# A change to a kernel

A Trainium2 kernel in raw Bass. Each change is traced through the code before it is run; then its result is given, and at the end why.

## The inputs

From the reference program:

~~~python
kernel_name = 'mk_conv_attn_hybrid_d4_conv_nhwc128_d0c0c3'
~~~

The reference program's inputs, by name, type and shape:

~~~text
x: float32 [4, 64, 64, 128]
L0_conv_w_in: float32 [128, 512]
L0_conv_conv_w: float32 [3, 3, 1, 256]
L0_conv_conv_b: float32 [256]
L0_conv_w_xproj: float32 [256, 40]
L0_conv_w_dt: float32 [8, 256]
L0_conv_b_dt: float32 [256]
L0_conv_A_log: float32 [256, 16]
L0_conv_D_param: float32 [256]
L0_conv_ln_w: float32 [256]
L0_conv_ln_b: float32 [256]
L0_conv_w_out: float32 [256, 128]
L1_conv_W_in: float32 [512, 128]
L1_conv_conv_w: float32 [256, 1, 3, 3]
L1_conv_conv_b: float32 [256]
L1_conv_x_proj_w: float32 [4, 40, 256]
L1_conv_dt_proj_w: float32 [4, 256, 8]
L1_conv_dt_proj_b: float32 [4, 256]
L1_conv_A_logs: float32 [1024, 16]
L1_conv_Ds: float32 [1024]
L1_conv_ln_w: float32 [256]
L1_conv_ln_b: float32 [256]
L1_conv_W_out: float32 [128, 256]
L2_attn_W1: float32 [256, 16]
L2_attn_b1: float32 [16]
L2_attn_w2: float32 [16, 1]
L2_attn_b2: float32 [1]
L2_ffn_gate_w: float32 [64, 128]
L2_ffn_gate_b: float32 [64]
L2_ffn_weight1: float32 [64, 129, 512]
L2_ffn_weight2: float32 [64, 513, 128]
L3_attn_Wq: float32 [128, 128]
L3_attn_bq: float32 [128]
L3_attn_Wk: float32 [128, 128]
L3_attn_bk: float32 [128]
L3_attn_Wv: float32 [128, 128]
L3_attn_bv: float32 [128]
L3_ffn_gate_w: float32 [64, 128]
L3_ffn_gate_b: float32 [64]
L3_ffn_weight1: float32 [64, 129, 512]
L3_ffn_weight2: float32 [64, 513, 128]
~~~

## The kernel

This version passes the check below. Parts that the changes do not touch are left out, as marked.

~~~python
import math
from contextlib import ExitStack
import concourse.bass as bass
from concourse import mybir
ALU = mybir.AluOpType
ACT = mybir.ActivationFunctionType
F32 = mybir.dt.float32
BF16 = mybir.dt.bfloat16
P = 128
L = 4096
W = 64
DI = 256
NS = 16
R = 8
T = 512
NCH = L // T
# ... lines 17 to 25 stand in the diff
NQ = NS // 2
NGR = DI // HP
# ... lines 28 to 33 left out
Y0, B0, M0 = 0, 2, 6
def program(nc, t, res, cdram, out, batches):
    ctx = ExitStack()
    def sb(name, shape, dt=F32):
        return ctx.enter_context(nc.sbuf_tensor(name, shape, dt))
    with ctx:
        ps = ctx.enter_context(nc.psum_tensor("ps", [P, 8, T], F32))
        counting = []
        def sem(name, credit=True):
            s = ctx.enter_context(nc.semaphore(name))
            if credit:
                counting.append(s)
            return s
        ds = bass.ds
        ident = sb("ident", [P, P])
        pair = sb("pair", [P, HP])
        anti = sb("anti", [P, HP])
# ... lines 51 to 54 left out
        eps = sb("eps", [P, 2])
        lay = []
        for n, kk in ((0, 1), (1, K)):
# ... lines 58 to 64 stand in the diff
        xT = sb("xT", [P, L])
        V = sb("V", [P, 2, L])
        ypad = sb("ypad", [P, 2, PW * PW])
# ... lines 68 to 75 stand in the diff
            starts[name] = total
            total += words
        def region(name, words, skipped=0):
            return arena[:, starts[name] + skipped:starts[name] + skipped + words]
        def whole(name):
            return region(name, sizes[name])
        D = whole("D").rearrange("p (n j t) -> p n j t", n=NS, j=4)
        wide = whole("wide").rearrange("p (a g t) -> p a g t", a=2, g=NGR)
        square = whole("Cs").rearrange("p (a h t) -> p a h t", a=2, h=2)
# ... lines 85 to 92 stand in the diff
        cr = whole("cr")
        BTs = whole("BTs").rearrange("p (a x) -> p a x", a=2)
        carry = whole("carry").rearrange("p (k x) -> p k x", k=K)
        f_bias = region("du", L // I8)
# ... lines 97 to 103 stand in the diff
        w1f, w1g = sb("w1f", [P, P]), sb("w1g", [P, P])
        b1c, w2c, b2c = sb("b1c", [P, 1]), sb("w2c", [P, 1]), sb("b2c", [P, 1])
        own = sb("own", [P, I8])
        w2pick = sb("w2pick", [P, 4, 32])
        before = sb("before", [P, T + 3 * P], BF16)
# ... lines 109 to 111 left out
        tanh = [region("D", PASS, i * PASS) for i in range(8)]
        scores = whole("duT")
        scoresT = region("G", 4 * T)
# ... lines 115 to 118 left out
        def in_g(*shape):
# ... lines 120 to 122 left out
            return v if len(shape) == 1 else v.rearrange("p (a b) -> p a b", a=shape[0])
        moe = [dict(gw=in_g(E64), gb=in_g(1), b1=in_g(4, E64), b2=in_g(P)) for _ in range(2)]
# ... lines 125 to 128 left out
        s_w = sem("weights_loaded", False)
        s_const = sem("constants_made", False)
        s_aexp = sem("decay_rates_made", False)
        bar = sem("stage_ended", False)
# ... lines 133 to 138 stand in the diff
            scan_sems.append(s)
            return s
        xp_done, cr_done = scan_sem("xproj_done"), scan_sem("c_b_ranks_copied")
        bt_ps, bt_done, c_sent = scan_sem("b_turned_psum"), scan_sem("b_turned"), scan_sem("c_in_dram")
        dt_done, ar_done = scan_sem("dt_done"), scan_sem("abs_relu_done")
# ... lines 144 to 149 left out
        g_done, ysum_done, evac = scan_sem("g_done"), scan_sem("ysum_done"), scan_sem("y_kept")
        carried = scan_sem("carry_saved")
        c_ready = [scan_sem(f"c_loaded{x}") for x in range(NCS)]
# ... lines 153 to 158 left out
        k_mu, k_yc, k_sq, k_var, k_rs = sem("mu_done"), sem("centred"), sem("squared"), sem("var_done"), sem("rstd")
        k_yn, k_yl, k_yg, k_op, k_res = sem("normed"), sem("affine"), sem("gated"), sem("out_proj"), sem("residual")
        l_mu, l_c, l_sq, l_var, l_rs, l_n = (sem("ln_mean"), sem("ln_centred"), sem("ln_squared"), sem("ln_var"),
# ... lines 162 to 185 left out
        def settled(e):
            e.sem_inc(waits_taken, 1)
# ... lines 188 to 192 left out
        def turned(v):
            return v[:, :, ::-1] if len(v.shape) == 3 else v[:, ::-1]
        def image(k, c):
            if k % 2 == 0:
                a = c * T if k == 0 else (NCH - 1) * T - c * T
                return Y[:, :, a:a + T].rearrange("p s (a b) -> p s a b", a=ROWS)
            a = c * ROWS if k == 1 else W - ROWS - c * ROWS
            return Y.rearrange("p s (h w) -> p s w h", w=W)[:, :, a:a + ROWS, :]
        def order(ly, k, c, h):
            if k % 2 == 0:
                return V[:, h, c * T:c * T + T]
            if ly == 0:
                return V[:, h, :].rearrange("p (h w) -> p w h", w=W)[:, c * ROWS:c * ROWS + ROWS, :]
            return V[:, h, :].rearrange("p (a g h w) -> p g a w h", a=4, g=4, h=16)[:, c // 2, 2 * (c % 2):2 * (c % 2) + 2]
# ... lines 207 to 217 left out
        def plan(ly):
            return [Step(ly, it) for it in range(ITS)]
        def coming(its, st, ahead):
            nx = its[st.it + ahead] if st.it + ahead < ITS else None
            return nx if nx and nx.opens else None
        def built(ly, its, st, n):
            if n >= 2:
                nx = its[st.it + 1] if st.it + 1 < ITS else None
                return (nx, n - 2) if nx and nx.opens else None
            return (st, n + NS - 2) if st.it and st.opens else None
        def by_pool(ly, p, n):
            return n % 2 == 1 if p == 0 else ly == 1 and n in (0, 1, 9, 13, 14, 15)
# ... lines 230 to 237 stand in the diff
            x = B0 + 2 * (i % 2)
            return ps[:, x:x + 2, :].rearrange("p a t -> p (a t)").rearrange("p (t u) -> p u t", u=2)
        class Pe:
            def __init__(s, e):
                s.e = e
            def xproj(s, ly, st, used):
                e, w = s.e, lay[ly]
                if used:
                    e.wait_ge(dut_done, used)
# ... lines 247 to 270 stand in the diff
                e.wait_ge(delta_done, prepped)
                for j in range(4):
                    for h in range(2):
                        m = e.transpose(ps[:, M0 + j // 2, (j % 2) * 2 * P + h * P:(j % 2) * 2 * P + h * P + P],
                                        du[:, h, j * P:j * P + P], ident[:, :])
                m.then_inc(dut_ps, 1)
            def inputs(s, ly, st, n):
# ... lines 278 to 288 left out
                for j in range(4):
                    for u in range(2):
                        g = 2 * h + u
                        for r in range(2):
                            at = 2 * HP * 2 * (1 - r) + HP * (3 - j) if st.turn_b else 2 * HP * 2 * r + HP * j
                            for x in range(2):
# ... lines 295 to 306 stand in the diff
                    for h in range(2):
                        y = ps[:, Y0 + h, :]
                        v = order(1, k, c, h)
                        if len(v.shape) == 4:
                            y = y.rearrange("p (a b c) -> p a b c", a=2, b=16)
                        e.matmul(y, skip[:, k, h, :], v, start=False, stop=False)
            def ysum(s, ly, st, n):
                e, i = s.e, st.it * NS + n
# ... lines 315 to 325 stand in the diff
                                 start=(q == 0), stop=(q == NQ - 1))
                m.then_inc(ysum_done, 1)
            def run(s, ly):
# ... lines 329 to 332 left out
                s.turn_du(its[0], 1)
                s.inputs(ly, its[0], 0)
# ... lines 335 to 340 stand in the diff
                    for n in range(NS):
                        if n + 1 < NS:
                            s.inputs(ly, st, n + 1)
                        elif nx:
# ... lines 345 to 362 stand in the diff
            def copy_rows(s, st):
                e, p = s.e, st.p
# ... lines 365 to 371 stand in the diff
                e.activation(BTs[:, p % 2, :], ps[:, M0, 0:4 * NS], ACT.Copy).then_inc(bt_done, 1)
            def diagonal(s, ly, st, n):
# ... lines 374 to 377 left out
                for x in range(4):
                    i = e.activation(D[:, n, x, :], anti[:, :] if st.turn_b else pair[:, :], ACT.Copy,
                                     scale=BTs[:, p % 2, NS * x + n:NS * x + n + 1])
                i.then_inc(d_act, 1)
# ... lines 382 to 394 stand in the diff
                e.activation(tmp[:, :, :], tmp[:, :, :], ACT.Exp, scale=-1.0).then_inc(ex_done, 1)
            def log(s, st):
# ... lines 397 to 399 left out
                e.activation(ps[:, M0:M0 + 2, :], tmp[:, :, :], ACT.Ln, bias=1.0)
            def square(s, st, turned_du):
# ... lines 402 to 404 left out
                e.activation(du[:, :, :], tmp[:, :, :], ACT.Square, scale=math.sqrt(0.5)).then_inc(lnsq_done, 1)
            def copy_du(s, st):
                e, it = s.e, st.it
                e.wait_ge(dut_ps, it + 1)
                if it >= 2:
# ... lines 410 to 421 stand in the diff
                    return
                e.wait_ge(scan_done, 2 * i + 2)
                x = 2 * (i % NHS)
                e.activation(carry[:, st.k, 2 * n:2 * n + 2], H[:, x:x + 2, T - 1], ACT.Copy).then_inc(carried, 1)
            def decays(s, ly, st, n):
# ... lines 427 to 430 left out
                for u in range(2):
                    j = it * TILES + 2 * n + u
                    if j >= NA:
                        e.wait_ge(scan_done, j - NA + 1)
                    g = 2 * h + u
                    d = wide[:, st.p % 2, g, :]
                    e.activation(decay[:, j % NA, :], turned(d) if st.turn_b else d, ACT.Exp,
                                 scale=w["na"][:, st.kw, g, q:q + 1]).then_inc(a_ready, 1)
            def run(s, ly):
# ... lines 440 to 457 left out
                for st in its:
                    nx = its[st.it + 1] if st.it + 1 < ITS else None
                    prep, late = coming(its, st, 2), coming(its, st, 1)
                    for n in range(NS):
                        if n + 2 < NS:
                            s.decays(ly, st, n + 2)
                        elif nx:
# ... lines 465 to 467 left out
                        elif ly == 0 and st.it:
                            s.keep_state(its[st.it - 1], NS - 1)
                        if late and n == 0:
                            s.abs_relu(ly, late, 1)
                        if late and n == 1:
                            s.copy_b(late)
                            s.exp(late)
                        if late and n == 2:
# ... lines 476 to 483 stand in the diff
                            s.copy_rows(prep)
                        if prep and n == 15:
                            s.abs_relu(ly, prep, 0)
# ... lines 487 to 494 stand in the diff
            def softplus_max(s, st):
                e, p = s.e, st.p
                e.wait_ge(w_done, p + 1)
                e.tensor_tensor(ps[:, M0:M0 + 2, :], ps[:, M0:M0 + 2, :], du[:, :, :], ALU.max).then_inc(mx_done, 1)
            def softplus_add(s, st):
                e, p = s.e, st.p
                e.wait_ge(mx_done, p + 1)
                e.tensor_tensor(delta[:, p % 2], ps[:, M0:M0 + 2, :], delta[:, p % 2], ALU.add).then_inc(delta_done, 1)
            def scan(s, ly, st, n, h):
# ... lines 504 to 508 left out
                if h == 0 and i >= NHS:
                    e.wait_ge(g_done, i - NHS + 1)
                    if s.saved(i - NHS):
                        e.wait_ge(carried, s.saved(i - NHS))
                first = zero[:, :]
                if st.c:
                    first = carry[:, st.k if ly == 0 else 0, 2 * n + h:2 * n + h + 1]
                e.tensor_tensor_scan(H[:, 2 * (i % NHS) + h, :], decay[:, j % NA, :], b_pair(i)[:, h, :], first,
                                     ALU.mult, ALU.add).then_inc(scan_done, 1)
# ... lines 518 to 520 left out
            def keep_state(s, ly, st, n):
                e, i = s.e, st.it * NS + n
                if st.last or ly == 0:
                    return
                e.wait_ge(scan_done, 2 * i + 2)
                x = 2 * (i % NHS)
                e.tensor_reduce(carry[:, 0, 2 * n:2 * n + 2], H[:, x:x + 2, T - 1:T],
                                axis=mybir.AxisListType.X, op=ALU.add).then_inc(carried, 1)
            def keep_y(s, st):
                e = s.e
                e.wait_ge(ysum_done, NS * (st.it + 1))
                y = ps[:, Y0:Y0 + 2, :]
                y = (turned(y) if st.back else y).rearrange("p s (a b) -> p s a b", a=ROWS)
                m = image(st.k, st.c)
                if st.k == 0:
                    e.tensor_copy(m, y).then_inc(evac, 1)
                else:
                    if st.it:
                        e.wait_ge(evac, st.it)
                    e.tensor_tensor(m, m, y, ALU.add).then_inc(evac, 1)
            def run(s, ly):
# ... lines 542 to 544 left out
                for st in its:
                    prep = coming(its, st, 1)
                    for n in range(NS):
                        s.scan(ly, st, n, 0)
                        if n:
# ... lines 550 to 564 stand in the diff
            def small(s, st):
                e, p = s.e, st.p
                e.wait_ge(lnsq_done, p + 1)
                e.tensor_tensor(du[:, :, :], tmp[:, :, :], du[:, :, :], ALU.subtract).then_inc(w_done, 1)
            def inputs(s, ly, st):
# ... lines 570 to 573 left out
                for h in range(2):
                    u = order(ly, st.k % 2, st.nat, h)
# ... lines 576 to 589 left out
            def diagonal(s, ly, st, n):
# ... lines 591 to 594 left out
                src = BTs[:, p % 2, n::NS].rearrange("p (j o) -> p j o", o=1).to_broadcast([P, 4, HP])
                mask = (anti if st.turn_b else pair)[:, :].rearrange("p (o t) -> p o t", o=1).to_broadcast([P, 4, HP])
                e.tensor_tensor(D[:, n], mask, src, ALU.mult).then_inc(d_pool, 1)
            def weigh(s, st, n):
                e, i = s.e, st.it * NS + n
                g = i // 2
                if n % 2 == 0:
                    e.wait_ge(c_ready[g % NCS], 32 * (g // NCS + 1))
                e.wait_ge(scan_done, 2 * i + 2)
                if i >= NGS:
                    e.wait_ge(ysum_done, i - NGS + 1)
                c = Cs[:, g % NCS:g % NCS + 1, :]
                c = turned(c) if st.turn_b else c
                e.tensor_tensor(G[:, 2 * (i % NGS):2 * (i % NGS) + 2, :], H[:, 2 * (i % NHS):2 * (i % NHS) + 2, :],
                                c.to_broadcast([P, 2, T]), ALU.mult).then_inc(g_done, 1)
# ... lines 610 to 629 left out
        class Sync:
            def __init__(s, e):
                s.e = e
            def send_c(s, ly, st):
                e, p = s.e, st.p
                e.wait_ge(cr_done, p + 1)
                if p >= 3:
# ... lines 637 to 643 stand in the diff
                    e.wait_ge(c_sent, 32 * (st.p + 1))
                if g >= NCS:
                    e.wait_ge(g_done, 2 * (g - NCS) + 2)
                x = g % NCS
                for u in range(2):
                    e.dma_start(Cs[HP * u:HP * u + HP, x, :], cdram[st.p % 3][2 * q + u:2 * q + u + 1, :].partition_broadcast(HP)).then_inc(c_ready[x], 16)
            def spread(s, ly, st):
                e, p = s.e, st.p
                e.wait_ge(delta_done, p + 1)
                if p >= 2:
                    e.wait_ge(scan_done, TILES * (st.it - (K if ly == 0 else 1)))
                for x in range(2):
                    for u in range(2):
                        e.dma_start(wide[HP * x:HP * x + HP, p % 2, u::2, :], delta[HP * u:HP * u + HP, p % 2, :, :]).then_inc(rep_done, 16)
# ... lines 658 to 677 left out
        def dve_front(e, ly, q):
# ... lines 679 to 706 left out
            for p in range(CP):
# ... lines 708 to 711 left out
                dst = acc[:, p % 2, :].rearrange("p (a b) -> p a b", a=16)
                for tap in range(9):
                    src = padv[:, 1, 16 * p + tap // 3:16 * p + tap // 3 + 16, tap % 3:tap % 3 + W]
# ... lines 715 to 756 left out
        def act_front(e, ly, q):
            w = lay[ly]
            e.wait_ge(gn_v, of(q, 2, 4))
            e.activation(gn[:, 6:7], gn[:, 4:5], ACT.Ln, bias=eps[:, 0:1]).then_inc(gn_a, 1)
            e.wait_ge(gn_a, of(q, 0, 2))
            e.activation(gn[:, 6:7], gn[:, 6:7], ACT.Exp, scale=-0.5).then_inc(gn_a, 1)
            e.wait_ge(border, of(q, 0, 1))
            for c in range(NCH):
                for h in range(2):
                    e.wait_ge(pr_done, of(q, 2 * c + h, 2 * NCH))
                    e.activation(padv[:, h, 1 + ROWS * c:1 + ROWS * c + ROWS, 1:1 + W],
                                 ps[:, 2 + 2 * (c % 2) + h, :].rearrange("p (a b) -> p a b", a=ROWS),
                                 ACT.Copy).then_inc(pad_done, 1)
            def silu(dst_h, row, rows, src, bias):
                if ly == 0:
                    e.activation(V[:, dst_h, row * W:(row + rows) * W], src, ACT.Silu, bias=bias).then_inc(silu_done, 1)
                else:
                    hg, wh = row // 16, row % 16
                    v = V[:, dst_h, hg * 1024:hg * 1024 + 1024].rearrange("p (g a b) -> p a g b", g=4, a=16)
                    e.activation(v[:, wh:wh + rows], src.rearrange("p (a g b) -> p a g b", a=rows, g=4),
                                 ACT.Silu, bias=bias).then_inc(silu_done, 1)
            for h, c in turns:
                if h == 0:
                    e.wait_ge(cv_done, of(q, c, NCH))
                    silu(0, ROWS * c, ROWS, ps[:, 6 + c % 2, :], w["cb"][:, 0:1])
                else:
                    e.wait_ge(cvd_done, of(q, 9 * c + 8, 9 * CP))
                    silu(1, 16 * c, 16, acc[:, c % 2, :], 0.0)
        def dve_back(e, ly, q):
# ... lines 786 to 791 stand in the diff
            def centre(c):
                e.wait_ge(k_mu, of(q, c, NCH))
                if c >= 2:
                    e.wait_ge(k_yn, of(q, 2 * (c - 2) + 1, 2 * NCH))
                for h in range(2):
                    e.tensor_tensor(yc[:, c % 2, h, :], Y[:, h, c * T:c * T + T], ps[:, c % 2, :], ALU.subtract).then_inc(k_yc, 1)
            def norm(c):
                e.wait_ge(k_rs, of(q, 2 * c + 1, 2 * NCH))
# ... lines 800 to 806 stand in the diff
                e.tensor_tensor(yn[:, c % 2], yn[:, c % 2], V[:, :, c * T:c * T + T], ALU.mult).then_inc(k_yg, 1)
            def add(c):
                e.wait_ge(k_op, of(q, c, NCH))
                e.tensor_tensor(xT[:, c * T:c * T + T], xT[:, c * T:c * T + T], ps[:, 4 + c % 2, :], ALU.add).then_inc(k_res, 1)
# ... lines 811 to 819 left out
        def pe_back(e, ly, q):
# ... lines 821 to 836 left out
            def var(c):
                e.wait_ge(k_sq, of(q, c, NCH))
                if c >= 2:
                    e.wait_ge(k_rs, of(q, 2 * (c - 2), 2 * NCH))
# ... lines 841 to 857 left out
        def act_back(e, ly, q):
# ... lines 859 to 863 left out
            settled(e)
            e.preload_act_table_set("natural_log_exp_and_others")
            def squared(c):
# ... lines 867 to 869 left out
                e.activation(square[:, c % 2], delta[:, c % 2], ACT.Square).then_inc(k_sq, 1)
            def rstd(c):
# ... lines 872 to 880 stand in the diff
                    e.activation(normed[:, c % 2, h, :], normed[:, c % 2, h, :], ACT.Identity, scale=w["lw"][:, h:h + 1],
                                 bias=w["lb"][:, h:h + 1]).then_inc(k_yl, 1)
# ... lines 883 to 889 left out
        def ln_pe(e, q, src):
            def mu(c):
                if c >= 2:
                    e.wait_ge(l_c, of(q, c - 2, NCH))
                e.matmul(ps[:, c % 2, :], mean128[:, :].to_broadcast([P, P]), src(c), start=True, stop=True).then_inc(l_mu, 1)
            def var(c):
                e.wait_ge(l_sq, of(q, c, NCH))
                if c >= 2:
                    e.wait_ge(l_rs, of(q, 2 * (c - 2), 2 * NCH))
                e.matmul(ps[:, 2 + c % 2, :], mean128[:, :].to_broadcast([P, P]), tmp[:, c % 2, :], start=True, stop=True).then_inc(l_var, 1)
# ... lines 900 to 904 left out
        def ln_act(e, q, dst):
            for i in range(NCH + 1):
                if i < NCH:
# ... lines 908 to 910 left out
                    e.activation(tmp[:, i % 2, :], dst(i), ACT.Square).then_inc(l_sq, 1)
                if i >= 1:
                    c = i - 1
# ... lines 914 to 922 stand in the diff
                    e.wait_ge(l_mu, of(q, i, NCH))
                    e.tensor_tensor(dst(i), src(i), ps[:, i % 2, :], ALU.subtract).then_inc(l_c, 1)
# ... lines 925 to 931 stand in the diff
        passes = [(J, off, min(PASS, J * T - off)) for J in range(1, JB + 1) for off in range(0, J * T, PASS)]
# ... lines 933 to 935 left out
        def walk(e, b, run):
            np_, nb_ = 0, 0
            for J in range(1, JB + 1):
                mine = [x for x in passes if x[0] == J]
                settled(e)
# ... lines 941 to 968 left out
        def pe_attn(e, b):
            ln_pe(e, b, cols(xT))
            for c in range(NCH):
                e.wait_ge(l_n, of(b, c, NCH))
# ... lines 973 to 1031 left out
        def act_attn(e, b):
# ... lines 1033 to 1044 left out
            def block_(J, r, blk, mine, prev):
# ... lines 1046 to 1049 left out
                for i, (off, N, p, bank) in enumerate(mine):
                    if i:
                        prev = (J, blk, mine[i - 1])
                    for u in range(4):
                        e.wait_ge(sc_mm, val(p, 4, u) - 2)
                        for c in range(4):
                            e.activation(tanh[(4 * u + c) % NT][:, 0:N], a_g[:, off:off + N], ACT.Tanh,
                                         bias=row_bias[:, 4 * c + u:4 * c + u + 1]).then_inc(th_done, 1)
                        if prev and u == 0:
                            exp(prev)
            def exp(prev):
# ... lines 1061 to 1063 left out
                e.activation(scores[:, 0:N], ps[:, 0:N // T, :].rearrange("p a t -> p (a t)"), ACT.Exp,
                             bias=b2c[:, :]).then_inc(e_done, 1)
# ... lines 1066 to 1107 left out
        B = batches
# ... lines 1109 to 1233 left out
        class ActTail:
            def norm(s, e, q, b):
                ln_act(e, q, cols(img(b)))
            def logits(s, e, f):
                for b in range(B):
                    for c in range(NCH):
# ... lines 1240 to 1242 left out
                        e.activation(logit[a:a + E64, b // 2, c * T:c * T + T], ps[a:a + E64, c % 2, :], ACT.Identity,
                                     bias=moe[f]["gb"][a:a + E64, :]).then_inc(lg_rdy, 1)
# ... lines 1245 to 1284 left out
            def attend(s, e, b):
# ... lines 1286 to 1290 left out
                for c in range(NCH):
# ... lines 1292 to 1294 left out
                    e.activation(tmp[:, c % 2, :], ps[:, c % 2, :], ACT.Identity, scale=kvs[:, NCH:NCH + 1],
                                 bias=kvs[:, NCH + 1:NCH + 2]).then_inc(q_out, 1)
# ... lines 1297 to 1380 left out
        class SyncTail(PoolTail):
            def experts(s, e, f):
                m = f + 2
                def load(g, u):
# ... lines 1385 to 1389 left out
                    e.dma_start(slots[2 * u + 1].rearrange("p (e h) -> p e h", e=EG),
                                t[f"u2_{m}"][ds(EG * g, EG), 0:HID, :].rearrange("e (p c) o -> p e (c o)", c=4)).then_inc(d_w2[u], 16)
# ... lines 1392 to 1394 left out
        def tail(e, x, load, store):
# ... lines 1396 to 1405 left out
            for f in range(2):
# ... lines 1407 to 1416 left out
                for b in range(B):
# ... lines 1418 to 1421 left out
                    if f == 0:
# ... lines 1423 to 1426 left out
                        store(res, b)
# ... lines 1428 to 1434 left out
        def _(e):
            n = 0
            for ly, w in enumerate(lay):
# ... lines 1438 to 1445 stand in the diff
            assert n == N_WEIGHTS
            with e.Fori(0, batches) as b:
                e.dma_start(xT[:], t["xT"][ds(b, 1)].rearrange("a p l -> (a p) l")).then_inc(s_x, 16)
                e.wait_ge(s_x, b * 16 + 16)
# ... lines 1450 to 1458 stand in the diff
                e.wait_ge(s_store, b * 16 + 16)
                settled(e)
                barrier(e, b * (NSTG + 2) + (NSTG + 1))
            loads = [B * 16]
            def load(what, b):
                if what == "weights":
                    for dst, name in ((wq, "wq"), (wk, "wk"), (wv, "wv"), (qkvb, "qkvb")):
                        e.dma_start(dst, t[name]).then_inc(s_w, 16)
                    for m, w in zip((2, 3), moe):
                        for name in ("gw", "gb", "b1", "b2"):
                            e.dma_start(w[name], t[f"{name}_{m}"]).then_inc(s_w, 16)
                    e.wait_ge(s_w, 16 * (N_WEIGHTS + 12))
                else:
                    e.dma_start(xT[:], res[b]).then_inc(s_x, 16)
# ... lines 1473 to 1475 left out
            def store(dst, b):
                e.dma_start(dst[b], xT[:]).then_inc(s_store, 16)
# ... lines 1478 to 1481 left out
        def _(e):
            e.memset(ident[:], 0.0).then_inc(s_const, 1)
# ... lines 1484 to 1488 left out
            e.memset(eps[:, 0:1], 1e-5).then_inc(s_const, 1)
            e.memset(eps[:, 1:2], 1e-10).then_inc(s_const, 1)
# ... lines 1491 to 1493 left out
            for s in counting:
                e.nop().then_inc(s, CR)
# ... lines 1496 to 1498 left out
            e.affine_select(out=anti[:], in_=anti[:], compare_op=ALU.not_equal, fill=1.0, base=1 - HP,
                            pattern=[[1, HP]], channel_multiplier=1).then_inc(s_const, 1)
# ... lines 1501 to 1528 left out
        def _(e):
            e.wait_ge(s_w, 16 * N_WEIGHTS)
            for ly, w in enumerate(lay):
                e.tensor_scalar(w["na"][:], w["na"][:], 85.0, None, ALU.min).then_inc(s_aexp, 1)
                kk = w["kk"]
# ... lines 1534 to 1559 left out
        def _(e):
# ... lines 1561 to 1563 left out
            for ly, w in enumerate(lay):
                e.activation(w["na"][:], w["na"][:], ACT.Exp).then_inc(s_aexp, 1)
# ... lines 1566 to 1584 left out
        def _(e):
            e.wait_ge(s_w, 16 * N_WEIGHTS)
            x = Pe(e)
            with e.Fori(0, batches) as b:
# ... lines 1589 to 1595 left out
                    barrier(e, b * (NSTG + 2) + (3 + 3 * ly))
                pe_attn(e, b)
# ... lines 1598 to 1604 stand in the diff
    from concourse import mybir as _mybir
    from concourse.bass_utils import run_bass_kernel_spmd as _run
    i = {k: np.asarray(v) for k, v in inputs.items()}
    B = i["x"].shape[0]
    def halves(a):
        return a.reshape(a.shape[0], 2, P, -1).transpose(2, 0, 1, 3)
    def pairs(a):
        return a.reshape(a.shape[0], NGR, HP, NQ, 2).transpose(4, 2, 0, 1, 3).reshape(P, a.shape[0], NGR, NQ)
    def c_b_ranks(a):
        return np.concatenate([a[..., R + NS:], a[..., R:R + NS], a[..., :R]], axis=-1)
    a = {"xT": i["x"].reshape(B, L, P).transpose(0, 2, 1)}
# ... lines 1616 to 1655 left out
    res = nc.dram_tensor("residual_dram", (B, P, L), _mybir.dt.float32, kind="Internal").ap()
# ... lines 1657 to 1660 left out
~~~

## The check

Each version is built for the chip and then run in the instruction-level simulator with its race detector on. The run must end, and the outputs must be finite and agree with the reference within bounds. A version can fail by a data race, a semaphore race, a deadlock, NaN or inf, wrong values, a read of memory that it has not written, or a refusal by the build. The simulator fills memory that was never written with NaN and refuses most reads of bytes that still belong to an earlier tile.

## Change 1, to the kernel above

~~~diff
--- before.py
+++ after.py
@@ -17,9 +17,10 @@
 TILES = 2 * NS
 K = 4
 ITS = K * NCH
-NA, NHS, NGS, NCS = 6, 3, 3, 4
+NA, NHS, NGS, NCS = 6, 4, 6, 4
 PW = W + 2
 CR = 64
+LAG = (2, 1, 1, 2, 2, 1, 1, 1, 1, 1, 2, 1, 2, 1, 2, 1)
 ROWS = T // W
 XR = 40
 HP = P // 2
@@ -58,7 +59,7 @@
             lay.append(dict(
                 kk=kk,
                 win=sb(f"win{n}", [P, 2 * DI]), cw=sb(f"cw{n}", [P, 2, 9]), cb=sb(f"cb{n}", [P, 2]),
-                wx=sb(f"wx{n}", [P, kk, 2, XR]), wdt=sb(f"wdt{n}", [XR, kk, DI]),
+                wx=sb(f"wx{n}", [P, kk, 2, XR]), wdt=sb(f"wdt{n}", [CR + XR, kk, DI]),
                 dtb=sb(f"dtb{n}", [P, kk, 2]), na=sb(f"na{n}", [P, kk, NGR, NQ]),
                 dd=sb(f"dd{n}", [P, kk, 2]), dsum=sb(f"dsum{n}", [P, 2, 2]),
                 lw=sb(f"lw{n}", [P, 2]), lb=sb(f"lb{n}", [P, 2]), wo=sb(f"wo{n}", [P, 2, P])))
@@ -68,8 +69,8 @@
         Y = ypad[:, :, 0:L]
         skip = ypad[:, :, L:L + 2 * P].rearrange("p d (h e) -> p d h e", h=2)
         dall = sb("dall", [P, 2])
-        sizes = dict(D=NS * 4 * HP, Cs=NCS * T, delta=4 * T, wide=2 * NGR * T, tmp=2 * T, H=2 * NHS * T, G=2 * NGS * T, a=NA * T,
-                     duT=4 * T, du=2 * T, cr=T, BTs=2 * 4 * NS, carry=K * TILES)
+        sizes = dict(D=NS * 4 * HP, Cs=NCS * T, delta=4 * T, wide=2 * NGR * T, tmp=2 * T, H=6 * T, G=6 * T, a=NA * T,
+                     duT=4 * T, du=2 * T, cr=T // 2, BTs=2 * 4 * NS, carry=K * TILES, spare=T // 2)
         arena = sb("arena", [P, sum(sizes.values())])
         starts, total = {}, 0
         for name, words in sizes.items():
@@ -85,8 +86,9 @@
         Cs = whole("Cs").rearrange("p (n t) -> p n t", t=T)
         delta = whole("delta").rearrange("p (a h t) -> p a h t", a=2, h=2)
         tmp = whole("tmp").rearrange("p (h t) -> p h t", h=2)
-        H = whole("H").rearrange("p (n t) -> p n t", t=T)
-        G = whole("G").rearrange("p (n t) -> p n t", t=T)
+        rstds = whole("H").rearrange("p (n t) -> p n t", t=T)
+        H = xT[:, :].rearrange("p (n t) -> p n t", t=T)
+        G = arena[:, starts["H"]:starts["H"] + 2 * NGS * T].rearrange("p (n t) -> p n t", t=T)
         decay = whole("a").rearrange("p (n t) -> p n t", t=T)
         duT = whole("duT").rearrange("p (a j d) -> p a j d", a=2, j=4)
         du = whole("du").rearrange("p (h t) -> p h t", h=2)
@@ -97,7 +99,7 @@
         row_bias = sb("row_bias", [P, A16])
         stats = sb("stats", [P, NCH, 6])
         gn = sb("gn", [P, 8])
-        xn = G[:, 0:2, :]
+        xn = region("G", 2 * T).rearrange("p (n t) -> p n t", t=T)
         diag = region("a", 9 * P).rearrange("p (a t) -> p a t", a=9)
         acc = region("H", 4 * T).rearrange("p (b t) -> p b t", b=2)
         normed = whole("duT").rearrange("p (a h t) -> p a h t", a=2, h=2)
@@ -133,6 +135,8 @@
         waits_taken = sem("waits_taken", False)
         s_x = sem("image_loaded", False)
         s_store = sem("result_stored", False)
+        x_kept = sem("image_kept_in_dram", False)
+        x_back = [sem(f"image_back{c}", False) for c in range(NCH)]
         scan_sems = []
         def scan_sem(name):
             s = sem(name, False)
@@ -230,8 +234,6 @@
         def built_count(ly, p, n):
             own = by_pool(ly, p, n)
             return sum(1 for x in range(p * NS + n + 1) if by_pool(ly, x // NS, x % NS) == own)
-        def by_block(v):
-            return v.rearrange("p (r j t) -> p j r t", r=2, j=4)
         def blocks(v):
             return v.rearrange("p (j r t) -> p j r t", r=2, j=4)
         def b_pair(i):
@@ -247,24 +249,31 @@
                 kx = st.k % 2 if ly == 1 else 0
                 cx = st.nat if ly == 1 else st.c
                 for h in range(2):
-                    src, dst = order(ly, kx, cx, h), ps[0:XR, M0, :]
-                    if len(src.shape) == 4:
-                        dst = dst.rearrange("p (a b c) -> p a b c", a=2, b=16)
-                    m = e.matmul(dst, w["wx"][:, st.kw, h, :], src, start=(h == 0), stop=(h == 1))
+                    src = order(ly, kx, cx, h)
+                    for r in range(2):
+                        dst = ps[CR * r:CR * r + XR, M0, 0:T // 2]
+                        if len(src.shape) == 4:
+                            half, dst = src[:, r], dst.rearrange("p (b c) -> p b c", b=16)
+                        else:
+                            half = src[:, T // 2 * r:T // 2 * r + T // 2]
+                        m = e.matmul(dst, w["wx"][:, st.kw, h, :], half, start=(h == 0), stop=(h == 1))
                 m.then_inc(xp_done, 1)
             def turn_b(s, st):
                 e = s.e
                 e.wait_ge(ar_done, 2 * st.p + 1)
                 for j in range(4):
-                    m = e.matmul(ps[:, M0, NS * j:NS * j + NS], cr[0:32, j * P:j * P + P], ident[0:32, NS:2 * NS],
-                                 start=True, stop=True)
+                    for r in range(2):
+                        m = e.matmul(ps[HP * r:HP * r + HP, M0, NS * j:NS * j + NS], cr[CR * r:CR * r + 32, j * HP:j * HP + HP],
+                                     ident[CR * r:CR * r + 32, CR * r + NS:CR * r + 2 * NS], start=True, stop=True)
                 m.then_inc(bt_ps, 1)
             def dt(s, ly, st):
                 e, w = s.e, lay[ly]
                 e.wait_ge(cr_done, st.p + 1)
                 for h in range(2):
-                    e.matmul(by_block(ps[:, M0 + h, :]), w["wdt"][32:XR, st.kw, h * P:h * P + P], cr[32:XR, :],
-                             start=True, stop=True).then_inc(dt_done, 1)
+                    for r in range(2):
+                        m = e.matmul(ps[:, M0 + r, T // 2 * h:T // 2 * h + T // 2], w["wdt"][CR * r + 32:CR * r + XR, st.kw, h * P:h * P + P],
+                                     cr[CR * r + 32:CR * r + XR, :], start=True, stop=True)
+                m.then_inc(dt_done, 1)
             def turn_du(s, st, prepped):
                 e = s.e
                 e.wait_ge(du_done, 2 * st.it + 2)
@@ -295,12 +304,6 @@
                                 m = e.matmul(b[HP * x:HP * x + HP, u, at:at + HP], duT[HP * r:HP * r + HP, it % 2, j, g * HP:g * HP + HP],
                                              D[HP * r:HP * r + HP, 2 * q + x, j, :], start=True, stop=True)
                 m.then_inc(b_ready, 1)
-            def kept(s, st):
-                e, k, c = s.e, st.k, st.c
-                for h in range(2):
-                    y = ps[:, Y0 + h, :]
-                    y = turned(y) if st.back else y
-                    e.matmul(y.rearrange("p (a b) -> p a b", a=ROWS), ident[:, :], image(k, c)[:, h], start=False, stop=False)
             def skipped(s, st):
                 e, k, c = s.e, st.k, st.c
                 if k < 2:
@@ -315,11 +318,6 @@
                 q, h = n // 2, n % 2
                 if n == 0 and st.it:
                     e.wait_ge(evac, st.it)
-                if n == NS // 2:
-                    if ly == 0:
-                        s.kept(st)
-                    else:
-                        s.skipped(st)
                 e.wait_ge(g_done, i + 1)
                 for u in range(2):
                     m = e.matmul(ps[HP * u:HP * u + HP, Y0 + h, :], pair[:, :], G[:, 2 * (i % NGS) + u, :],
@@ -335,6 +333,7 @@
                 if its[1].opens:
                     s.xproj(ly, its[1], 1)
                     s.dt(ly, its[1])
+                summed = 0
                 for st in its:
                     nx = its[st.it + 1] if st.it + 1 < ITS else None
                     prep, late = coming(its, st, 2), coming(its, st, 1)
@@ -345,18 +344,21 @@
                             s.inputs(ly, nx, 0)
                         if late and n == 0:
                             s.turn_b(late)
+                        if ly == 1 and n == 7:
+                            s.skipped(st)
                         if nx and n == 10:
                             s.turn_du(nx, nx.p + 1)
                         if prep and n == 12:
                             s.xproj(ly, prep, st.it + 2)
                         if prep and n == 14:
                             s.dt(ly, prep)
-                        if n >= 2:
-                            s.ysum(ly, st, n - 2)
-                        elif st.it:
-                            s.ysum(ly, its[st.it - 1], n + NS - 2)
-                s.ysum(ly, its[-1], NS - 2)
-                s.ysum(ly, its[-1], NS - 1)
+                        to = st.it * NS + n - 1 - LAG[n]
+                        while summed < to:
+                            s.ysum(ly, its[summed // NS], summed % NS)
+                            summed += 1
+                while summed < ITS * NS:
+                    s.ysum(ly, its[summed // NS], summed % NS)
+                    summed += 1
         class Act:
             def __init__(s, e):
                 s.e = e
@@ -365,7 +367,7 @@
                 e.wait_ge(xp_done, p + 1)
                 if p:
                     e.wait_ge(c_sent, 32 * p)
-                e.activation(blocks(cr[0:XR, :]), by_block(ps[0:XR, M0, :]), ACT.Copy).then_inc(cr_done, 1)
+                e.activation(cr[0:CR + XR, :], ps[0:CR + XR, M0, 0:T // 2], ACT.Copy).then_inc(cr_done, 1)
             def copy_b(s, st):
                 e, p = s.e, st.p
                 e.wait_ge(bt_ps, p + 1)
@@ -382,13 +384,14 @@
             def abs_relu(s, ly, st, h):
                 e, p = s.e, st.p
                 bias = lay[ly]["dtb"][:, st.kw, h:h + 1]
-                e.wait_ge(dt_done, 2 * p + h + 1)
+                e.wait_ge(dt_done, p + 1)
                 if h == 0 and p:
                     e.wait_ge(delta_done, p)
                 if h == 0 and p >= 2:
                     e.wait_ge(rep_done, 64 * (p - 1))
-                e.activation(tmp[:, h, :], ps[:, M0 + h, :], ACT.Abs, bias=bias)
-                e.activation(delta[:, p % 2, h, :], ps[:, M0 + h, :], ACT.Relu, bias=bias).then_inc(ar_done, 1)
+                raw = ps[:, M0:M0 + 2, T // 2 * h:T // 2 * h + T // 2]
+                e.activation(tmp[:, h, :].rearrange("p (r t) -> p r t", r=2), raw, ACT.Abs, bias=bias)
+                e.activation(delta[:, p % 2, h, :].rearrange("p (r t) -> p r t", r=2), raw, ACT.Relu, bias=bias).then_inc(ar_done, 1)
             def exp(s, st):
                 e, p = s.e, st.p
                 e.wait_ge(ar_done, 2 * p + 2)
@@ -410,12 +413,6 @@
                     e.wait_ge(b_ready, NS * (it - 1))
                 e.activation(duT[:, it % 2].rearrange("p j d -> p (j d)"), ps[:, M0:M0 + 2, :].rearrange("p a t -> p (a t)"),
                              ACT.Copy).then_inc(dut_done, 1)
-            def keep_y(s, st):
-                e = s.e
-                e.wait_ge(ysum_done, NS * (st.it + 1))
-                y = ps[:, Y0:Y0 + 2, :]
-                y = turned(y) if st.back else y
-                e.activation(image(st.k, st.c), y.rearrange("p s (a b) -> p s a b", a=ROWS), ACT.Copy).then_inc(evac, 1)
             def keep_state(s, st, n):
                 e, i = s.e, st.it * NS + n
                 if st.last:
@@ -476,8 +473,6 @@
                             s.log(late)
                         if late and n == 3:
                             s.square(late, st.it + 1)
-                        if ly == 0 and st.it and n == 2:
-                            s.keep_y(its[st.it - 1])
                         if nx and n == 11:
                             s.copy_du(nx)
                         if prep and n == 13:
@@ -487,8 +482,6 @@
                         made = built(ly, its, st, n)
                         if made and not by_pool(ly, made[0].p, made[1]):
                             s.diagonal(ly, *made)
-                if ly == 0:
-                    s.keep_y(its[-1])
         class Dve:
             def __init__(s, e):
                 s.e = e
@@ -550,15 +543,14 @@
                             s.keep_state(ly, st, n - 1)
                         elif st.it:
                             s.keep_state(ly, its[st.it - 1], NS - 1)
-                        if ly == 1 and st.it and n == 2:
+                        if st.it and n == 3:
                             s.keep_y(its[st.it - 1])
                         s.scan(ly, st, n, 1)
                         if prep and n == 6:
                             s.softplus_max(prep)
                         if prep and n == 7:
                             s.softplus_add(prep)
-                if ly == 1:
-                    s.keep_y(its[-1])
+                s.keep_y(its[-1])
         class Pool:
             def __init__(s, e):
                 s.e = e
@@ -637,7 +629,7 @@
                     e.wait_ge(g_done, NS * (st.it - 2 * (K if ly == 0 else 1)))
                 for r in range(2):
                     e.dma_start(cdram[p % 3].rearrange("n (r j t) -> n r j t", r=2, j=4)[:, r],
-                                blocks(cr[0:NS, :])[:, :, r, :]).then_inc(c_sent, 16)
+                                cr[CR * r:CR * r + NS, :].rearrange("p (j t) -> p j t", j=4)).then_inc(c_sent, 16)
             def load_c(s, st, q):
                 e, g = s.e, st.it * (NS // 2) + q
                 if q == 0 and st.opens:
@@ -786,6 +778,7 @@
             for c in range(NCH):
                 if c >= 2:
                     e.wait_ge(zp, of(q, 2 * (c - 2) + 1, 2 * NCH))
+                e.wait_ge(x_back[c], q * 16 + 16)
                 e.tensor_scalar(xn[:, c % 2, :], xT[:, c * T:c * T + T], gn[:, 6:7], gn[:, 7:8],
                                 ALU.mult, ALU.add).then_inc(zx, 1)
             yc, yn = delta, normed
@@ -800,7 +793,7 @@
                 if c >= 2:
                     e.wait_ge(k_op, of(q, c - 2, NCH))
                 for h in range(2):
-                    e.tensor_tensor(yn[:, c % 2, h, :], yc[:, c % 2, h, :], H[:, c % 2, :], ALU.mult).then_inc(k_yn, 1)
+                    e.tensor_tensor(yn[:, c % 2, h, :], yc[:, c % 2, h, :], rstds[:, c % 2, :], ALU.mult).then_inc(k_yn, 1)
             def gate(c):
                 for h in range(2):
                     e.wait_ge(k_yl, of(q, 2 * c + h, 2 * NCH))
@@ -872,9 +865,9 @@
                 e.wait_ge(k_var, of(q, c, NCH))
                 if c >= 2:
                     e.wait_ge(k_yn, of(q, 2 * (c - 2) + 1, 2 * NCH))
-                e.activation(H[:, 2 + c % 2, :], ps[:, 2 + c % 2, :], ACT.Ln, bias=eps[:, 0:1]).then_inc(k_rs, 1)
+                e.activation(rstds[:, 2 + c % 2, :], ps[:, 2 + c % 2, :], ACT.Ln, bias=eps[:, 0:1]).then_inc(k_rs, 1)
                 e.wait_ge(k_rs, of(q, 2 * c, 2 * NCH))
-                e.activation(H[:, c % 2, :], H[:, 2 + c % 2, :], ACT.Exp, scale=-0.5).then_inc(k_rs, 1)
+                e.activation(rstds[:, c % 2, :], rstds[:, 2 + c % 2, :], ACT.Exp, scale=-0.5).then_inc(k_rs, 1)
             def affine(c):
                 for h in range(2):
                     e.wait_ge(k_yn, of(q, 2 * c + h, 2 * NCH))
@@ -914,9 +907,9 @@
                     e.wait_ge(l_var, of(q, c, NCH))
                     if c >= 2:
                         e.wait_ge(l_n, of(q, c - 2, NCH))
-                    e.activation(H[:, 2 + c % 2, :], ps[:, 2 + c % 2, :], ACT.Ln, bias=eps[:, 0:1]).then_inc(l_rs, 1)
+                    e.activation(rstds[:, 2 + c % 2, :], ps[:, 2 + c % 2, :], ACT.Ln, bias=eps[:, 0:1]).then_inc(l_rs, 1)
                     e.wait_ge(l_rs, of(q, 2 * c, 2 * NCH))
-                    e.activation(H[:, c % 2, :], H[:, 2 + c % 2, :], ACT.Exp, scale=-0.5).then_inc(l_rs, 1)
+                    e.activation(rstds[:, c % 2, :], rstds[:, 2 + c % 2, :], ACT.Exp, scale=-0.5).then_inc(l_rs, 1)
         def ln_dve(e, q, src, dst):
             for i in range(NCH + 1):
                 if i < NCH:
@@ -925,7 +918,7 @@
                 if i >= 1:
                     c = i - 1
                     e.wait_ge(l_rs, of(q, 2 * c + 1, 2 * NCH))
-                    e.tensor_tensor(dst(c), dst(c), H[:, c % 2, :], ALU.mult).then_inc(l_n, 1)
+                    e.tensor_tensor(dst(c), dst(c), rstds[:, c % 2, :], ALU.mult).then_inc(l_n, 1)
         def cols(v):
             return lambda c: v[:, c * T:c * T + T]
         JB = L // T
@@ -1438,8 +1431,9 @@
                 for name in ("win", "cw", "cb", "wx", "dtb", "na", "dd", "lw", "lb", "wo"):
                     e.dma_start(w[name][:], t[f"{name}{ly}"]).then_inc(s_w, 16)
                     n += 1
-                e.dma_start(w["wdt"][32:XR], t[f"wdt{ly}"]).then_inc(s_w, 16)
-                n += 1
+                for r in range(2):
+                    e.dma_start(w["wdt"][CR * r + 32:CR * r + XR], t[f"wdt{ly}"]).then_inc(s_w, 16)
+                    n += 1
             for dst, name in ((w1f, "w1f"), (w1g, "w1g"), (b1c, "b1c"), (w2c, "w2c"), (b2c, "b2c")):
                 e.dma_start(dst[:], t[name]).then_inc(s_w, 16)
                 n += 1
@@ -1450,9 +1444,16 @@
                 settled(e)
                 barrier(e, b * (NSTG + 2))
                 for ly in range(2):
+                    source = (t["xT"], res)[ly][ds(b, 1)].rearrange("a p l -> (a p) l")
+                    if ly == 1:
+                        e.dma_start(source, xT[:]).then_inc(x_kept, 16)
+                        e.wait_ge(x_kept, b * 16 + 16)
+                        settled(e)
                     barrier(e, b * (NSTG + 2) + (1 + 3 * ly))
                     Sync(e).run(ly)
                     barrier(e, b * (NSTG + 2) + (2 + 3 * ly))
+                    for c in range(NCH):
+                        e.dma_start(xT[:, c * T:c * T + T], source[:, c * T:c * T + T]).then_inc(x_back[c], 16)
                     barrier(e, b * (NSTG + 2) + (3 + 3 * ly))
                 barrier(e, b * (NSTG + 2) + NSTG)
                 e.dma_start(res[ds(b, 1)].rearrange("a p l -> (a p) l"), xT[:]).then_inc(s_store, 16)
@@ -1598,7 +1599,7 @@
                 barrier(e, b * (NSTG + 2) + NSTG)
                 barrier(e, b * (NSTG + 2) + (NSTG + 1))
             tail(e, PeTail(), lambda *a: None, lambda *a: None)
-N_WEIGHTS = 2 * 11 + 5
+N_WEIGHTS = 2 * 12 + 5
 def kernel(**inputs):
     import numpy as np
     import concourse.bacc as _bacc
~~~

### Trace

1. Diff in order.
- Constants: NHS 3→4, NGS 3→6, new `LAG`.
- `wdt` grows to 104 partitions.
- Arena: `H=6*T`, `G=6*T` kept as sizes, `cr=T//2`, `spare=T//2`.
- Views: `rstds` on region H, `H` on `xT`, `G` from `starts["H"]`, `xn` on region G.
- Semaphores `x_kept`, `x_back[c]`.
- PE: `xproj`, `turn_b`, `dt` split by r, `dt` over bank M0 (6) and bank 7; `kept` removed, `skipped` moved, `ysum` paced by LAG.
- ACT: `copy_rows` on 104 partitions, `abs_relu` reads half columns of both banks, `keep_y` removed.
- DVE: `keep_y` in both layers at n==3.
- Sync: `send_c` source, image store and reload, two `wdt` loads. DVE back waits for `x_back`. N_WEIGHTS is 29.

2. Space. `H` needs 2*4 = 8 slots of 512 words, which is 4096 = L, exactly `xT`. `G` needs 12*512 words from `starts["H"]`; H and G are adjacent in `sizes`, 6T+6T = 12T, so it ends where `a` begins. `cr` plus `spare` is T as before. `wdt` adds no free bytes per partition. This closes.

3. Is `xT` lost to the scan? Layer 0 reloads from `t["xT"]`. Layer 1 first runs `e.dma_start(source, xT[:]).then_inc(x_kept, 16)` and waits `b * 16 + 16` before barrier 1+3*ly, ahead of any layer 1 scan. The reload is issued after barrier 2+3*ly, when scanning has ended, and DVE waits `x_back[c] >= q*16+16`, one 16 per layer per batch. `add(c)` comes later on DVE than those waits. Each chunk has its own semaphore, so one DMA's partial completions cannot fill another's count. Closed by these lines.

4. `xproj` addresses. r=0 writes partitions 0..39 and r=1 64..103 of bank 6, columns 0..255. These are quadrants 0–1 and 2–3, so the `start` of one does not clear the other's bits; the Trainium skill's PSUM page limits the zero region to the written quadrants. For layer 1 odd k, `src[:, r]` is [P,16,16] and `dst` becomes 16x16. `kx` is 0 for layer 0, so a 3-D source does not arise. Column 256r+64j+t lands at `cr[64r+rank, 64j+t]`, the same meaning that the old block copy gave.

5. `copy_rows` reads partitions 0..103, though 40..63 are not written by `xproj`. Were they ever written? The conv of the front, read from `ps[:, 6 + c % 2, :]`, fills bank 6 on all partitions; later `dt`, `log` and the transposes refill it, ordered through `dut_done`. The stale values go to `cr[40:64]`, which `cr[CR*r:CR*r+32]` and `cr[CR*r+32:CR*r+XR]` never touch. Finite and unused.

6. `dt` contracts rows 32..39 (r=0) and 96..103 (r=1) on both operands, with `wdt` loaded at both places; 2*12+5 = 29 loads matches. Row tiles write banks 6 and 7 separately. `turn_b` selects with `ident[64r:64r+32, 64r+16:64r+32]`, giving B rows 16..31 on partition 64r+t, column 16j+n, as before. Its two row tiles write one bank but different quadrants.

7. Pacing of `ysum`. `to = 16*it + n - 1 - LAG[n]`: n=0 gives 16it-3, n=2 gives 16it, n=3 gives 16it, n=4 gives 16it+2. So the previous step's sum 15 is issued at n=2, and DVE's `keep_y` at n==3 can be met. The sums with n=0 and 1 follow at n=4, waiting on `evac >= it`. At n=7, before its own `while`, `to` was 6-1-1 = 4 at n=6, so both Y banks have their `start`, and `skipped` accumulates. `weigh` i waits for sum i-6, well behind; no cycle appears. The final `while` drains the rest.

8. `keep_y` for layer 0 adds the old image on DVE in place of `kept`; `evac >= st.it` guards the previous result, and k==0 copies. One PSUM input only, legal for VectorE. Closes.

9. Bank use of `abs_relu`. Before, h=0 read bank 6 and h=1 read bank 7. Now `raw = ps[:, M0:M0 + 2, T // 2 * h:T // 2 * h + T // 2]`: h=0 reads columns 0..255 of both banks, h=1 columns 256..511 of both. The wait in `turn_b` is unchanged: `e.wait_ge(ar_done, 2 * st.p + 1)`, met when only h=0 has finished. It then writes bank 6, columns 0..63, all four quadrants. Is h=1 ordered against that write?

10. Take p=1. ACT runs `abs_relu(ly, prep, 0)` at n==15, raising `ar_done` to 3. PE at the next step's n==0 runs `turn_b(late)`, waiting for 3. ACT at that same n==0 runs `abs_relu(ly, late, 1)`, whose only wait is `dt_done >= 2`, already satisfied, and which makes two reads of bank 6. `ar_done` reaches 4 after them, and nothing on PE waits for 4 before `turn_b`. The first ACT line that depends on the turned data is `copy_b` at n==1. So PE writes bank 6 while ACT may read bank 6, on the same quadrants, unordered. The columns are disjoint, so the bytes do not clash and values survive in a byte view; but the Trainium skill's PSUM page says a PE write and a ScalarE read of one bank and quadrant collide even at different addresses. Under the old split the same wait was sufficient, since h=1 was in bank 7.

11. The other `dt`/`abs_relu` pairing is sound: `dt_done` now rises once after both banks, so h=0 does not read a bank that PE still fills. `softplus_max` and `log` come after h=1 on ACT or through its semaphores.

12. Weighing. Addresses, image reload, pacing and weight counts close. The remaining fault is the stale wait in `turn_b`, open for each opening step that takes this `late` path, since no semaphore separates the two accesses. A PSUM bank conflict reported by the race detector is the forecast; the doubt is whether the disjoint columns let it pass.

Verdict before the run: it fails with a data race (chance of passing: 30 in 100).

### Result

The version failed with a data race.

~~~text
PsumBankConflict: PSUM bank conflict (core 0): PE WRITE(ps) and the earlier Activation READ(ps) both use PSUM bank 6, partitions 0-31, and nothing orders them: the earlier instruction is Activation instruction #37 and engine PE is only synchronized with Activation instructions through #35.
Prior Instruction I-19221 : ACT Activation out=[dt.float32@arena_set+6656:[[26368, 128], [1, 512]]] in=[dt.float32@ps_set+3328:[[4096, 128], [512, 2], [1, 256]], dt.float32@dtb0_set+1:[[2, 128], [1, 1]], 1, 0] func=ActivationFunctionType.Relu  update:S[abs_relu_done]++1
Current Instruction I-31649 :  PE Matmult wait:S[abs_relu_done]>=1 out=[dt.float32@ps_set+3072:[[4096, 64], [1, 16]]] in=[dt.float32@ident_set+16:[[128, 32], [1, 16]], dt.float32@arena_set+25600:[[26368, 32], [1, 64]]] start_tensor_calc=True stop_tensor_calc=True tile_size=(32, 64) tile_position=(0, 0) 
~~~

## Trying a fix

Step 10 found this fault. The message shows it already at p=0: PE waits for abs_relu_done>=1, which covers Activation #35, while #37, the Relu with h=1 (`dtb0_set+1`, `ps_set+3328`), may still be reading bank 6. `turn_b` has to wait for both halves.

~~~diff
--- before.py
+++ after.py
@@ -261,5 +261,5 @@
             def turn_b(s, st):
                 e = s.e
-                e.wait_ge(ar_done, 2 * st.p + 1)
+                e.wait_ge(ar_done, 2 * st.p + 2)
                 for j in range(4):
                     for r in range(2):
~~~

`ar_done` reaches 2p+2 only after both halves have read banks 6 and 7, so the turned B is written after them. ACT issues the h=1 half before `copy_b`, the first line that needs PE's result, so no cycle appears. The numbers #35 and #37 suggest the same order in the left-out prologue. What remains is a second fault that the first hid: the two row tiles of `turn_b` in one bank, the reload of `xT`, or the `ysum` pacing. Chance of passing: 77 in 100.

The patched version gave wrong values.

~~~text
output 0 (4, 64, 64, 128): relative error 1.979e-01 (under 2e-2 is asked for); farthest at (1, 25, 32, 109): -319.2750549316406 for -3742.9111328125
~~~

### A second try, on top of the first

The bank conflict of the first try is gone, and a second fault that it hid now shows: wrong values at output 0, with relative error 1.979e-01. In the old layer 0, `kept` adds `image(k, c)` to the Y banks in every step, k=0 included, before ACT copies the sum back. Those reads passed the check, so `Y` already held finite values before k=0. They are likely the skip term made with `dall`, since `skipped` runs only in layer 1; the writer is in a left-out line. The change drops `kept`, and DVE's `keep_y` does `tensor_copy` at `st.k == 0` in both layers, which overwrites those values. A repair has to add at k=0 in layer 0 and still copy at k=0 in layer 1. Passing `ly` to `keep_y` does this and leaves the work on DVE.

~~~diff
--- before.py
+++ after.py
@@ -520,5 +520,5 @@
                 e.tensor_reduce(carry[:, 0, 2 * n:2 * n + 2], H[:, x:x + 2, T - 1:T],
                                 axis=mybir.AxisListType.X, op=ALU.add).then_inc(carried, 1)
-            def keep_y(s, st):
+            def keep_y(s, ly, st):
                 e = s.e
                 e.wait_ge(ysum_done, NS * (st.it + 1))
@@ -526,5 +526,5 @@
                 y = (turned(y) if st.back else y).rearrange("p s (a b) -> p s a b", a=ROWS)
                 m = image(st.k, st.c)
-                if st.k == 0:
+                if ly == 1 and st.k == 0:
                     e.tensor_copy(m, y).then_inc(evac, 1)
                 else:
@@ -545,5 +545,5 @@
                             s.keep_state(ly, its[st.it - 1], NS - 1)
                         if st.it and n == 3:
-                            s.keep_y(its[st.it - 1])
+                            s.keep_y(ly, its[st.it - 1])
                         s.scan(ly, st, n, 1)
                         if prep and n == 6:
@@ -551,5 +551,5 @@
                         if prep and n == 7:
                             s.softplus_add(prep)
-                s.keep_y(its[-1])
+                s.keep_y(ly, its[-1])
         class Pool:
             def __init__(s, e):
~~~

Layer 0 then adds every step's sum to what `Y` held, as `kept` did, and layer 1 is unchanged. The old `kept` read `Y` on PE at n=8, so its writer was ordered before PE's later sums; DVE waits for all 16 sums of the step and should inherit that order. Each step still raises `evac` once. The risk is an ordering that ran through a left-out line, or another wrong value. Chance of passing: 86 in 100.

The patched version passed the check.

The patched version passed, and the patch cures both faults; it was not run on a chip. The first try's run showed that the longer wait ends the bank conflict; the second hunk ran only together with it. That `Y` holds the skip term, and that the prologue has the same order, remain guesses at left-out lines. The second try named only values from before k=0, but there is more to lose: in layer 0 the carry is kept per `st.k`, and `spread` counts back `K` steps to the previous opening step, so k changes fastest there. From c=1 on, a step with k=0 therefore also finds sums that k=1 and k=3 added for earlier c, and from c=4 on those of k=2 too. Given up are the overlap of `turn_b` with the h=1 reads and the plain copy at k=0 in layer 0.

## Why change 1 failed

Two rules decide the case. The first is about banks: the Trainium skill's PSUM page says that a TensorE write and a ScalarE read in one bank and quadrant at once raise `PSUM_COLLISION`, with wrong data for the reader, disjoint columns included. A chip is therefore harmed when the two overlap in time; not run. Before the change `ps[:, M0 + h, :]` kept h=1 in bank 7, which `turn_b` does not write, so a count that covered h=0 alone was enough.

The second is about accumulation: a step that replaces a read, add and store has to add what was there on every trip on which the old one did, unless that was zero or another step supplies it. Before the change `kept` had no exception for k=0, which protected what `Y` held. The copy at `st.k == 0` fitted layer 1, where one carry slot serves every k, so that all steps of k=0 come before those of the next k, and where `skipped` supplies a term through PE. It did not fit layer 0, where the four k take turns and the copy overwrites sums already added to the same part of `Y`.

The trace in hindsight. The forecast of a data race was right, and steps 9 and 10 decided it. Step 10 worked p=1 with the count 3; the run met the same line at p=0.

Step 7 is false in "n=4 gives 16it+2": LAG[4] is 2, so 4-1-2 gives 16it+1. "The sums with n=0 and 1 follow at n=4" is false: sum 0 goes at n=4, sums 1 and 2 at n=5.

Step 8's "Closes" missed the second fault, which the first try's run brought out as wrong values. Its "k==0 copies" describes the line but was not held against `kept`, which added at k=0 too. The patched version adds there in layer 0 and passes. Step 12's "The remaining fault" falls with it, as there were two.

Step 5 inferred the conv's writes from left-out lines. The doubt in step 12 about disjoint columns is settled: the detector goes by bank and partitions.

To carry over. When a change spreads what one semaphore count covers over both PSUM banks, recount each wait on it by bank and quadrant, not by columns. When an accumulating step is removed, check that every trip still adds what it added, and read from the loop order what earlier trips have already stored there.
